# A change to a kernel

A Trainium2 kernel in raw Bass. Each change is traced through the code before it is run; then its result is given, and at the end why.

## The inputs

From the reference program:

~~~python
kernel_name = 'mk_seq_postln_d1_jaxref_r8_6f9bcb'
~~~

The reference program's inputs, by name, type and shape:

~~~text
L0_attn_x: float32 [4, 512, 256]
L0_attn_A_log: float32 [256, 16]
L0_attn_D: float32 [256]
L0_attn_W_x: float32 [96, 256]
L0_attn_W_dt: float32 [256, 64]
L0_attn_b_dt: float32 [256]
L0_ffn_router_w: float32 [256, 8]
L0_ffn_w1: float32 [8, 256, 1024]
L0_ffn_w2: float32 [8, 512, 256]
L0_ffn_w_gate: float32 [256, 1024]
L0_ffn_w_up: float32 [256, 1024]
L0_ffn_w_down: float32 [1024, 256]
~~~

## The kernel

This version passes the check below. Parts that the changes do not touch are left out, as marked.

~~~python
from contextlib import ExitStack
import numpy as np
import concourse.bass as bass
from concourse import mybir
P = 128
NB = 4
L = 512
T = NB * L
D = 256
DT = D // P
NS = 16
GC = P // NS
NG = D // GC
NQ = NG // 4
R = 64
XR = R + 2 * NS
TT = L // P
E = 8
INTER = 512
SI = 1024
NI = SI // P
NBLK = (2 * T) // P + E - 1
REGION = T
NLIST = E * REGION + P
TRASH = T
EPS = 1e-5
F32 = mybir.dt.float32
F32R = mybir.dt.float32r
BF16 = mybir.dt.bfloat16
I32 = mybir.dt.int32
# ... lines 31 to 33 left out
ds = bass.ds
# ... lines 35 to 51 left out
VECTOR_AT = {4: ["down0"], 6: ["turn0", "turn1"], 8: ["down1"], 12: ["back0", "back1"], 15: ["delta"],
             17: ["u0", "dx", "tokens"], 18: ["first"], 19: ["u1"], 22: ["second", "u2"], 23: ["ex"], 24: ["u3"],
# ... lines 54 to 56 left out
           27: ["g4"], 31: ["g6"]}
SHARED_ACT = {22: 0, 24: 1, 26: 2, 28: 3}
# ... lines 59 to 65 stand in the diff
        late = name.startswith(("down", "scatter")) or name == "landed"
        m = b + (1 if name in PREP_STEPS else -2 if late else -1)
        if not isinstance(b, int) or 0 <= m < NB:
# ... lines 69 to 79 left out
def uses(m, name):
    k = BANK[name]
    u = m + (-1 if name in PREP else 0 if name in TURN else 1)
    inside = not isinstance(u, int)
    prep, middle, turn = in_bank(k, PREP), in_bank(k, MIDDLE + DOWN), in_bank(k, TURN)
    if inside:
        before, there = (u + 1) * prep + (u - 1) * middle + u * turn, ORDER
    else:
        before = min(u + 1, NB) * prep + max(u - 1, 0) * middle + min(max(u, 0), NB) * turn
        there = ((PREP if u < NB - 1 else []) + (MIDDLE + DOWN if u > 0 else []) + (TURN if 0 <= u < NB else []))
    return before + in_bank(k, [n for n in ORDER[:ORDER.index(name)] if n in there]) + 1
PACK = [("wp", DT * XR), ("bcsel", 2 * P), ("bdt", DT), ("dpar", DT), ("alog", NG), ("ysel", 4 * 32),
        ("ident", P), ("lower", 2 * P), ("rw", DT * E), ("rev", E), ("region", E), ("expert", E), ("block", NBLK)]
COL = {}
for _name, _n in PACK:
    COL[_name] = (sum(n for _, n in COL.values()) if COL else 0, _n)
# ... lines 96 to 102 stand in the diff
        def at(name, shape, dt=F32, offset=None):
            size = int(np.prod(shape[1:])) * (2 if dt == BF16 else 4)
            if offset is None:
                offset = top[0]
                top[0] += (size + 31) // 32 * 32
            return nc.alloc_sbuf_tensor_at(name, shape, dt, offset=offset)
        def sem(name):
            return ctx.enter_context(nc.semaphore(name))
        pk = at("pack", [P, NPACK])
        def col(name, rows=P):
            o, n = COL[name]
            return pk[0:rows, o:o + n]
# ... lines 115 to 121 stand in the diff
        mhalf = at("mhalf", [P, TT])
# ... lines 123 to 130 stand in the diff
        key = at("key", [P, 2, TT, E])
        oh = at("oh", [P, 2, TT, E])
# ... lines 133 to 136 left out
        mx = at("mx", [P, 2, TT])
        kk = at("kk", [P, 2, TT])
# ... lines 139 to 148 stand in the diff
        btw_offset = top[0]
        btw = at("btw", [1, NBLK, E])
        btc = at("btc", [1, 8, NBLK])
        info = at("info", [1, 2, NBLK], I32)
        lgt = at("lgt", [2 * E, L], F32, btw_offset)
        rT_offset = top[0]
        rT = at("rT", [P, DT, L])
        xn4 = at("xn4", [P, TT, D])
# ... lines 157 to 181 left out
        wdt = at("wdt", [R, D])
        aneg = at("aneg", [P, NG])
        dp1 = at("dp1", [P, DT])
        end_scan = top[0]
        assert end_scan <= nc.sbuf_usable_end, (end_scan, nc.sbuf_usable_end)
        w1_bytes = 2 * DT * 2 * INTER * 4
        w1_offset = epoch - E // 2 * w1_bytes
        assert w1_offset == th_offset - NI * D * 4
# ... lines 190 to 206 stand in the diff
        fin_ve = at("fin_ve", [P, NB * TT])
        fin_rs = at("fin_rs", [P, NB * TT])
# ... lines 209 to 214 stand in the diff
        gate_p, up_p = [bank[0], bank[2]], [bank[1], bank[3]]
        xt_p, at_p, out_p = bank[4], bank[5], bank[6:8]
        packed = sem("packed")
        x_in = sem("x_in")
        sel_in = sem("sel_in")
# ... lines 220 to 226 stand in the diff
        drained = [sem(f"work_drained{k}") for k in range(3)]
        z_exp = sem("z_exp")
# ... lines 229 to 247 left out
        xn_out = sem("xn_out")
        xhi_ready = sem("xhi_ready")
# ... lines 250 to 256 stand in the diff
        info_ready = sem("info_ready")
        raw_in = [sem(f"raw_in{k}") for k in range(3)]
# ... lines 259 to 266 stand in the diff
        xbT_ready = sem("xbT_ready")
        gate_full = sem("gate_full")
        up_full = sem("up_full")
        sg_ready = sem("sg_ready")
        ab_ready = sem("ab_ready")
        at_full = sem("at_full")
# ... lines 273 to 280 stand in the diff
        info_step = sem("info_step")
        fin_ready = sem("fin_ready")
        last_ready = sem("last_ready")
        fin_out = sem("fin_out")
        block = ctx.enter_context(nc.Block())
# ... lines 286 to 300 left out
        def alone(eng):
            eng.sem_inc(passed, 1)
# ... lines 303 to 314 left out
        def _(pe):
# ... lines 316 to 470 left out
            def turn_rows(i, c):
                pe.wait_ge(rows_in[c % 4], 16 * i + 16 * (c // 4 + 1))
# ... lines 473 to 477 left out
            def up(i, c):
                expert = pe.value_load(info[0:1, 0, ds(i * 4 + c, 1)], min_val=0, max_val=E - 1)
                base = pe.snap((E - 1) * (2 * DT * 2 * INTER) - expert * (2 * DT * 2 * INTER))
                pe.wait_ge(lo_split, pe.snap(expert * DT + DT))
# ... lines 482 to 499 left out
            def down(i, c):
                expert = pe.value_load(info[0:1, 0, ds(i * 4 + c, 1)], min_val=0, max_val=E - 1)
                base = pe.snap(expert * (INTER // P * D))
                pe.wait_ge(aT_ready, 4 * i + c + 1)
                if c >= 2:
                    pe.wait_ge(ob_ready, 4 * i + c - 1)
# ... lines 506 to 509 left out
            pe.wait_ge(info_ready, 1)
# ... lines 511 to 525 left out
        def _(se):
            act_ = nc.scalar.activation
            def prep(m, name):
                if name == "dp":
                    w = filled(se, m, name)
                    act_(dps[:, :], w[0:XR, :], ACT.Copy).then_inc(drained[BANK[name]], 1)
                elif name in ("z0", "z1"):
                    dt = int(name[1])
                    if not (isinstance(m, int) and m == 0):
                        se.wait_ge(lo_ready, DT * m)
# ... lines 536 to 538 left out
                    act_(rel[:, dt, :], w[:, :], ACT.Relu, bias=bias).then_inc(drained[BANK[name]], 1)
                elif name == "log":
                    drain_of(se, m, "z1")
                    act_(lnt[:, :, :], lnt[:, :, :], ACT.Exp, scale=-1.0).then_inc(z_exp, 1)
                    se.wait_ge(z_exp, m + 1)
                    act_(lnt[:, :, :], lnt[:, :, :], ACT.Ln, bias=1.0).then_inc(z_log, 1)
                elif name in ("B", "C"):
                    w = filled(se, m, name)
                    if not (isinstance(m, int) and m < 2):
                        se.wait_ge(hc_ready, NG * (m - 1))
                    o = parity(se, m) * 2 * L + "BC".index(name) * L
                    act_(bc_flat[:, ds(o, L)], w[:, :], ACT.Copy).then_inc(drained[BANK[name]], 1)
                else:
                    i = int(name[2])
                    se.wait_ge((delta_ready, dx_ready)[i], m + 1)
                    if not (isinstance(m, int) and m == 0):
                        se.wait_ge(moved, 128 * m)
                    act_(hi[i][:, :, :], (rel, lnt)[i][:, :, :], ACT.Copy).then_inc(hi_ready, 1)
            def post(m, name):
                if name in ("turn0", "turn1"):
                    i = int(name[4])
                    se.wait_ge(rstd_ready, 2 * m + i + 1)
                    if xn_of(m) is xn4:
                        if i == 0:
                            se.wait_ge(xn_out, 16 * (m + 1))
                        if not (isinstance(m, int) and m == 0):
                            drain_of(se, m - 1, f"down{i}")
# ... lines 566 to 570 left out
                elif name in ("back0", "back1"):
                    dt = int(name[4])
                    w = filled(se, m, name)
                    act_(xhi[:, dt, :], w[:, :], ACT.Copy).then_inc(xhi_ready, 1)
                elif name == "logits":
                    w = filled(se, m, name)
                    act_(lgt[:, :], w[0:2 * E, :], ACT.Copy).then_inc(drained[BANK[name]], 1)
                elif name == "ex":
                    se.wait_ge(picked, m + 1)
                    act_(ex[:, :], gap[:, :], ACT.Exp).then_inc(ex_ready, 1)
# ... lines 581 to 588 stand in the diff
                    act_(th[:, i % 2, :], w[:, :], ACT.Tanh, scale=0.5).then_inc(drained[BANK[name]], 1)
            def batch(b, groups):
                for n in groups:
                    se.wait_ge(decay_in, NG * b + n + 1)
                    act_(da[n % 2][:, :], da[n % 2][:, :], ACT.Exp,
                         scale=aneg[:, n:n + 1]).then_inc(decay_ready, 1)
                    for m, name in side_steps(SCALAR_AT, b, n):
                        (prep if name in PREP_STEPS else post)(m, name)
                    if isinstance(b, int) and b == 0 and n in SHARED_ACT:
                        side, k = divmod(SHARED_ACT[n], DT)
                        se.wait_ge(shared_in, 16)
                        act_(wg_hi[:, side, k, :], wg_raw[:, side, k, :], ACT.Copy).then_inc(const_ready, 1)
            se.wait_ge(packed, 16)
            act_(aneg[:, :], col("alog"), ACT.Exp).then_inc(const_ready, 1)
            act_(rw[:, :, 0, :], col("rw").rearrange("p (k e) -> p k e", e=E), ACT.Copy).then_inc(const_ready, 1)
            act_(lower[:, :, :].rearrange("p k e -> p (k e)"), col("lower"), ACT.Copy).then_inc(const_ready, 1)
            se.wait_ge(sel_in, 16)
            act_(sel[:, :, :], sel_raw[:, :, :], ACT.Copy).then_inc(const_ready, 1)
            for name in ("dp", "z0", "z1"):
                prep(0, name)
            drain_of(se, 0, "z1")
            for dt in range(DT):
                act_(lnt[:, dt, :], lnt[:, dt, :], ACT.Exp, scale=-1.0).then_inc((first["exp"], z_exp)[dt], 1)
            for dt in range(DT):
                se.wait_ge((first["exp"], z_exp)[dt], 1)
                act_(lnt[:, dt, :], lnt[:, dt, :], ACT.Ln, bias=1.0).then_inc((first["log"], z_log)[dt], 1)
            for dt in range(DT):
                for i in range(2):
                    se.wait_ge(((first["delta"], first["dx"]), (delta_ready, dx_ready))[dt][i], 1)
                    act_(hi[i][:, dt, :], (rel, lnt)[i][:, dt, :],
                         ACT.Copy).then_inc((first["hi"], hi_ready)[dt], 1)
                prep(0, "BC"[dt])
            se.wait_ge(dconst, SCAN_DVE)
# ... lines 622 to 628 left out
            def split(j):
                se.wait_ge(raw_in[j % 3], 16 * (j // 3 + 1))
                if j in W1_FREE:
                    filled(se, NB - 1, W1_FREE[j])
                act_(w1[:, E - 1 - j // DT, 0, j % DT, :], w1_raw[:, j % 3, :], ACT.Copy).then_inc(hi_split, 1)
# ... lines 634 to 643 left out
            def rows(i, c):
                se.wait_ge(xt_full, 4 * i + c + 1)
                if c >= 2:
                    se.wait_ge(up_full, 4 * i + c - 1)
                act_(xbT[:, c % 2, 0, :, :].rearrange("p k t -> p (k t)"), xt_p[:, 0:D],
                     ACT.Copy).then_inc(xb_hi_ready, 1)
            def silu(i, c):
                se.wait_ge(gate_full, 4 * i + c + 1)
                if c >= 2:
                    se.wait_ge(ab_ready, 4 * i + c - 1)
# ... lines 654 to 664 stand in the diff
                split(j)
            silu(0, 0)
            def step(i, c):
                if c + 2 < NBLK:
                    rows(i, c + 2)
                if c + 1 < NBLK:
                    silu(i, c + 1)
                if c >= 1:
                    scale(i, c - 1)
            blocks(se, step)
            scale(0, NBLK - 1)
            for b in range(NB - 1):
# ... lines 677 to 683 stand in the diff
        def _(ve_):
            tt = nc.vector.tensor_tensor
            chain = {"k": 0}
            def prep(m, name):
                if name == "delta":
                    ve_.wait_ge(z_log, m + 1)
                    tt(out=rel[:, :, :], in0=rel[:, :, :], in1=lnt[:, :, :], op=ALU.add).then_inc(delta_ready, 1)
                elif name == "dx":
                    t0 = start(ve_, m)
# ... lines 693 to 695 left out
                    tt(out=lnt[:, :, :], in0=rel[:, :, :], in1=xT[:, :, ds(t0, L)], op=ALU.mult).then_inc(dx_ready, 1)
            def drive(b, n, bo):
# ... lines 698 to 702 left out
                tt(out=bx[:, n % 2, :], in0=dxp[n % 2][:, :], in1=bc_flat[:, ds(bo, L)],
                   op=ALU.mult).then_inc(bx_ready, 1)
            def scan(b, n):
# ... lines 706 to 709 left out
                nc.vector.tensor_tensor_scan(out=h[:, n % 4, :], data0=da[n % 2][:, :], data1=bx[:, n % 2, :],
                                             initial=0.0, op0=ALU.mult, op1=ALU.add).then_inc(scanned, 1)
            def take_y(b, dt):
                t0 = start(ve_, b)
                ve_.wait_ge(y_quads, NQ * b + 4 * dt + 4)
                nc.vector.scalar_tensor_tensor(out=rT[:, dt, :], in0=xT[:, dt, ds(t0, L)], scalar=dp1[:, dt:dt + 1],
                                               in1=yp[:, :], op0=ALU.mult, op1=ALU.add).then_inc(y_taken, 1)
            def post(m, name):
                def link(instr):
                    chain["k"] += 1
                    instr.then_inc(rt_step, 1)
                    ve_.wait_ge(rt_step, RT_STEPS * m + chain["k"])
# ... lines 722 to 736 left out
                elif name in ("back0", "back1"):
# ... lines 738 to 740 left out
                    tt(out=xlo[:, dt, :], in0=w[:, :], in1=xhi[:, dt, :].bitcast(F32),
                       op=ALU.subtract).then_inc(drained[BANK[name]], 1)
                elif name == "tokens":
# ... lines 744 to 747 left out
                    tt(out=lg[:, :, :], in0=lg[:, :, :], in1=parts[:, :, 1, :],
                       op=ALU.add).then_inc(drained[BANK[name]], 1)
                elif name in ("first", "second"):
# ... lines 751 to 758 left out
                    link(tt(out=oh[:, k], in0=per_expert(rev), in1=per_token(kk[:, k, :]), op=ALU.is_equal))
                    if k == 0:
                        link(nc.vector.scalar_tensor_tensor(
                            out=lg2[:, :, :], in0=oh[:, 0], scalar=-3e38, in1=lg[:, :, :],
                            op0=ALU.mult, op1=ALU.add))
                    else:
                        link(tt(out=gap[:, :], in0=mx[:, 1, :], in1=mx[:, 0, :], op=ALU.subtract))
                        tt(out=oh_b[:, :, :], in0=oh[:, 0], in1=oh[:, 1], op=ALU.add).then_inc(picked, 1)
# ... lines 767 to 774 stand in the diff
                    for t in range(TT):
                        link(tt(out=offs[:, t + 1, :], in0=offs[:, t, :], in1=tot[:, t, :], op=ALU.add))
                    tt(out=rk[:, :, :], in0=w[:, 0:TT * E].rearrange("p (t e) -> p t e", e=E),
                       in1=offs[:, 0:TT, :], op=ALU.add).then_inc(drained[BANK[name]], 1)
                    drain_of(ve_, m, name)
                    link(nc.vector.tensor_copy(offs[:, 0, :], offs[:, TT, :]))
# ... lines 781 to 795 stand in the diff
                    w = filled(ve_, m, name)
                    nc.vector.scalar_tensor_tensor(out=act[:, i, :], in0=th[:, i % 2, :], scalar=1.0, in1=w[:, :],
                                                   op0=ALU.add, op1=ALU.mult).then_inc(drained[BANK[name]], 1)
                    if i % 2 and not (isinstance(m, int) and m == NB - 1 and i < NI - 1):
                        drain_of(ve_, m, name)
                        tt(out=act[:, i, :], in0=act[:, i, :], in1=gh[:, i % 2, :],
                           op=ALU.mult).then_inc(gated_ready[1], 1)
                else:
# ... lines 804 to 809 left out
                    tt(out=x4 if last else gh[:, i, :], in0=w[:, :], in1=x4,
                       op=ALU.add).then_inc(drained[BANK[name]], 1)
            def batch(b, groups):
# ... lines 813 to 815 left out
                for n in groups:
# ... lines 817 to 827 left out
                    if isinstance(b, int) and b == 0 and n in SHARED_DVE:
                        side, k = divmod(SHARED_DVE[n], DT)
                        ve_.wait_ge(const_ready, SCAN_ACT + SHARED_DVE[n] + 1)
                        tt(out=wg_lo[:, side, k, :], in0=wg_raw[:, side, k, :],
                           in1=wg_hi[:, side, k, :].bitcast(F32), op=ALU.subtract).then_inc(dconst, 1)
            nc.vector.memset(mhalf[:, :], -0.5).then_inc(dconst, 1)
            nc.vector.memset(offs[:, 0, :], 0.0).then_inc(dconst, 1)
            nc.vector.memset(xn4[:, 0, :], 0.0).then_inc(dconst, 1)
            ve_.wait_ge(packed, 16)
            nc.vector.tensor_scalar_add(dp1[:, :], col("dpar"), 1.0).then_inc(dconst, 1)
            ve_.wait_ge(const_ready, 2)
            nc.vector.tensor_scalar_mul(aneg[:, :], aneg[:, :], -1.0).then_inc(dconst, 1)
            tt(out=rw[:, :, 1, :], in0=col("rw").rearrange("p (k e) -> p k e", e=E),
               in1=rw[:, :, 0, :].bitcast(F32), op=ALU.subtract).then_inc(dconst, 1)
            ve_.wait_ge(x_in, 16)
            for dt in range(DT):
                ve_.wait_ge((first["log"], z_log)[dt], 1)
                tt(out=rel[:, dt, :], in0=rel[:, dt, :], in1=lnt[:, dt, :],
                   op=ALU.add).then_inc((first["delta"], delta_ready)[dt], 1)
                ve_.wait_ge((first["delta"], delta_ready)[dt], 1)
                tt(out=lnt[:, dt, :], in0=rel[:, dt, :], in1=xT[:, dt, 0:L],
                   op=ALU.mult).then_inc((first["dx"], dx_ready)[dt], 1)
                for i in range(2):
# ... lines 851 to 853 left out
                    tt(out=lo[i][:, dt, :], in0=(rel, lnt)[i][:, dt, :], in1=hi[i][:, dt, :].bitcast(F32),
                       op=ALU.subtract).then_inc((first["lo"], lo_ready)[dt], 1)
# ... lines 856 to 868 left out
            def split(j):
                ve_.wait_ge(hi_split, j + 1)
                at_ = w1[:, E - 1 - j // DT, :, j % DT, :]
                tt(out=at_[:, 1, :], in0=w1_raw[:, j % 3, :], in1=at_[:, 0, :].bitcast(F32),
                   op=ALU.subtract).then_inc(lo_split, 1)
# ... lines 874 to 882 left out
            def link(instr):
                blk["k"] += 1
                instr.then_inc(info_step, 1)
                ve_.wait_ge(info_step, blk["k"])
            def by_expert(ap):
                return ap.unsqueeze(1).to_broadcast([1, NBLK, E])
            def by_block(ap):
                return ap.unsqueeze(2).to_broadcast([1, NBLK, E])
            number, expert = col("block", 1), col("expert", 1)
            link(nc.vector.tensor_scalar_add(cnti[:, 0, :], offs[0:1, 0, :], float(P - 1)))
            link(nc.vector.tensor_single_scalar(cnti[:, 1, :], cnti[:, 0, :], 7, op=ALU.arith_shift_right))
            link(nc.vector.tensor_copy(cnt[:, 0, :], cnti[:, 1, :]))
            link(nc.vector.memset(cnt[:, 1, :], 1.0))
            link(nc.vector.tensor_tensor_scan(out=cnt[:, 2, :], data0=cnt[:, 1, :], data1=cnt[:, 0, :],
                                              initial=0.0, op0=ALU.mult, op1=ALU.add))
            link(tt(out=cnt[:, 3, :], in0=cnt[:, 2, :], in1=cnt[:, 0, :], op=ALU.subtract))
            link(tt(out=btw[:, :, :], in0=by_block(number), in1=by_expert(cnt[:, 2, :]), op=ALU.is_ge))
            link(nc.vector.tensor_reduce(out=btc[:, 0, :], in_=btw[:, :, :], axis=AX, op=ALU.add))
            link(nc.vector.tensor_scalar(out=btc[:, 1, :], in0=btc[:, 0, :], scalar1=float(E), scalar2=None,
                                         op0=ALU.is_lt))
            link(nc.vector.tensor_scalar(out=btc[:, 2, :], in0=btc[:, 0, :], scalar1=float(E - 1), scalar2=None,
                                         op0=ALU.min))
            link(tt(out=btw[:, :, :], in0=by_expert(expert), in1=by_block(btc[:, 2, :]), op=ALU.is_equal))
            link(tt(out=btw[:, :, :], in0=btw[:, :, :], in1=by_expert(cnt[:, 3, :]), op=ALU.mult))
            link(nc.vector.tensor_reduce(out=btc[:, 3, :], in_=btw[:, :, :], axis=AX, op=ALU.add))
            link(tt(out=btc[:, 4, :], in0=number, in1=btc[:, 3, :], op=ALU.subtract))
            link(nc.vector.tensor_scalar(out=btc[:, 5, :], in0=btc[:, 4, :], scalar1=float(P),
                                         scalar2=-float(E * REGION), op0=ALU.mult, op1=ALU.add))
            link(nc.vector.scalar_tensor_tensor(out=btc[:, 6, :], in0=btc[:, 2, :], scalar=float(REGION),
                                                in1=btc[:, 5, :], op0=ALU.mult, op1=ALU.add))
            link(tt(out=btc[:, 7, :], in0=btc[:, 6, :], in1=btc[:, 1, :], op=ALU.mult))
            link(nc.vector.tensor_copy(info[:, 0, :], btc[:, 2, :]))
            nc.vector.tensor_scalar_add(info[:, 1, :], btc[:, 7, :], float(E * REGION)).then_inc(info_ready, 1)
            for j in (8, 9):
                split(j)
            post(NB - 1, "down0")
            for j in (10, 11):
                split(j)
            post(NB - 1, "down1")
            def rows_lo(i, c):
                ve_.wait_ge(xb_hi_ready, 4 * i + c + 1)
                at_ = xbT[:, c % 2, :, :, :].rearrange("p s k t -> p s (k t)")
                tt(out=at_[:, 1, :], in0=xt_p[:, 0:D], in1=at_[:, 0, :].bitcast(F32),
                   op=ALU.subtract).then_inc(xbT_ready, 1)
            def gated(i, c):
# ... lines 928 to 931 left out
                tt(out=ab[:, c % 2, :], in0=up_p[c % 2][:, :], in1=sg[:, c % 2, :], op=ALU.mult).then_inc(ab_ready, 1)
# ... lines 933 to 937 left out
            rows_lo(0, 0)
# ... lines 939 to 945 stand in the diff
                    rows_lo(i, c + 2)
                if c + 1 < NBLK:
# ... lines 948 to 957 stand in the diff
                    s = nc.vector.bn_aggr(fin_mv[:, b * TT + t, :], fin_bn[:, b * TT + t, :])
                s.then_inc(stats, 1)
# ... lines 960 to 966 stand in the diff
        @block.gpsimd
        def _(po):
            def rstd_of(lo_, hi_, done, k, buffers):
                r = slice(lo_, hi_)
                mv, ve, mhalf, rstd, nbias = buffers
                var, mean = mv[:, r, 1:2].squeeze(2), mv[:, r, 0:1].squeeze(2)
                alone(po)
                po.tensor_scalar(out=ve[:, r], in0=var, scalar1=EPS, scalar2=None, op0=ALU.add).then_inc(rs_step, 1)
# ... lines 975 to 977 left out
                po.tensor_scalar(out=nbias[:, r], in0=mean, scalar1=-1.0, scalar2=None,
                                 op0=ALU.mult).then_inc(rs_step, 1)
                po.wait_ge(rs_step, 2 * k + 2 + own)
                alone(po)
                po.tensor_tensor(out=nbias[:, r], in0=nbias[:, r], in1=rstd[:, r], op=ALU.mult).then_inc(done, 1)
            def prep(m, name):
# ... lines 984 to 987 left out
                po.tensor_tensor(out=lo[i][:, :, :], in0=(rel, lnt)[i][:, :, :], in1=hi[i][:, :, :].bitcast(F32),
                                 op=ALU.subtract).then_inc(lo_ready, 1)
            def post(m, name):
# ... lines 991 to 994 left out
                elif name[0] == "g":
                    i = int(name[1:])
                    drain_of(po, m, f"u{i}")
                    alone(po)
                    po.tensor_tensor(out=act[:, i, :], in0=act[:, i, :], in1=gh[:, i % 2, :],
                                     op=ALU.mult).then_inc(gated_ready[i % 2], 1)
                elif name == "landed":
                    po.wait_ge(scattered, 128 * (m + 1))
# ... lines 1003 to 1011 stand in the diff
                co = parity(po, b) * 2 * L + L
                if not isinstance(co, int):
                    co = po.snap(co)
                for n in groups:
# ... lines 1016 to 1018 left out
                    if not (isinstance(b, int) and NG * b + n < 8):
                        po.wait_ge(y_quads, NQ * b + (n - 8) // 4 + 1)
                    alone(po)
                    po.tensor_tensor(out=hc[:, n % 8, :], in0=h[:, n % 4, :], in1=bc_flat[:, ds(co, L)],
                                     op=ALU.mult).then_inc(hc_ready, 1)
# ... lines 1024 to 1029 stand in the diff
            po.wait_ge(padded, 16)
            for b in range(1, NB - 1):
# ... lines 1032 to 1039 left out
            for j in range(2 * TT):
                if j == 0:
# ... lines 1042 to 1073 stand in the diff
                rstd_of(b * TT, (b + 1) * TT, fin_rstd, 2 * NB + b, (fin_mv, fin_ve, fin_half, fin_rs, fin_nb))
        @block.sync
        def _(sp):
            sp.dma_start(pk[:, :], A["pack"]).then_inc(packed, 16)
# ... lines 1078 to 1084 stand in the diff
                    sp.wait_ge(drive_in, NG * (m - 1))
                    alone(sp)
                for i in range(2):
                    sp.wait_ge(lo_ready, DT * m + i + 1)
                    alone(sp)
                    for side, src in ((0, hi[i]), (1, lo[i])):
                        for up_ in range(2):
                            to = slice(64 * (up_ ^ side), 64 * (up_ ^ side) + 64)
                            dst = hl[i][to, ds(par, 1), up_::2, :].rearrange("p a c l -> p (a c) l")
# ... lines 1094 to 1097 left out
            def store(m, name):
                dst = rows_of((xn_d, acc_d)[name == "down1"], m)
# ... lines 1100 to 1104 left out
                sp.dma_start(dst, src).then_inc((xn_out, sums_out)[name == "down1"], 16)
            for dt in range(DT):
                for i in range(2):
                    sp.wait_ge((first["lo"], lo_ready)[dt], i + 1)
                    for side, src in ((0, hi[i]), (1, lo[i])):
                        for up_ in range(2):
                            to = slice(64 * (up_ ^ side), 64 * (up_ ^ side) + 64)
# ... lines 1112 to 1114 left out
            for b in range(1, NB):
                sp.wait_ge(x_in, 16 * b)
                sp.dma_start(xT[:, :, b * L:(b + 1) * L], A["xT"][:, :, b * L:(b + 1) * L]).then_inc(x_in, 16)
            sp.dma_start(wg_raw[:, :, :, :], A["wgu"]).then_inc(shared_in, 16)
# ... lines 1119 to 1125 stand in the diff
                store(b - 1, "turn1")
                moves(b + 1)
                store(b - 1, "down1")
            store(NB - 2, "turn1")
            def load_piece(j):
                if j >= 3:
                    sp.wait_ge(lo_split, j - 2)
# ... lines 1133 to 1150 stand in the diff
            store(NB - 1, "turn1")
            load_piece(3)
# ... lines 1153 to 1155 left out
            sp.dma_start(w2[:, :, :, :], A["w2"]).then_inc(w2_in, 16)
            for j in range(7, 13):
                load_piece(j)
# ... lines 1159 to 1183 stand in the diff
                else:
                    sp.wait_ge(last_ready, 1)
                sp.dma_start(out[b * L:(b + 1) * L, :].rearrange("(t p) d -> p t d", p=P),
                             fin_o[:, b, :, :]).then_inc(fin_out, 16)
            sp.wait_ge(fin_out, 16 * NB)
def kernel(**inputs):
# ... lines 1190 to 1201 left out
        "rw": tiles(np.asarray(inputs["L0_ffn_router_w"])).reshape(P, -1),
    }
    row = np.arange(P)
# ... lines 1205 to 1209 left out
    for j in range(8):
        sel[:, j, :] = (row[:, None] % 64) == (GC * j + chan)[None, :]
    bcsel = np.zeros((P, 2, P), np.float32)
# ... lines 1213 to 1216 left out
    parts["ysel"] = ysel.reshape(P, -1)
    parts["ident"] = np.eye(P, dtype=np.float32)
    parts["lower"] = np.concatenate([np.triu(np.ones((P, P), np.float32), 1), np.ones((P, P), np.float32)], axis=1)
# ... lines 1220 to 1227 stand in the diff
        "wdt": np.ascontiguousarray(w_dt.T),
        "sel": sel,
        "wgu": np.ascontiguousarray(np.stack([tiles(np.asarray(inputs["L0_ffn_w_gate"])),
                                              tiles(np.asarray(inputs["L0_ffn_w_up"]))], axis=1)),
# ... lines 1232 to 1238 stand in the diff
    args = {n: nc.dram_tensor(f"in_{n}", a.shape, mybir.dt.from_np(a.dtype), kind="ExternalInput").ap()
            for n, a in arrays.items()}
    out = nc.dram_tensor("out", (T, D), F32, kind="ExternalOutput").ap()
# ... lines 1242 to 1244 left out
~~~

## The check

Each version is built for the chip and then run in the instruction-level simulator with its race detector on. The run must end, and the outputs must be finite and agree with the reference within bounds. A version can fail by a data race, a semaphore race, a deadlock, NaN or inf, wrong values, a read of memory that it has not written, or a refusal by the build. The simulator fills memory that was never written with NaN and refuses most reads of bytes that still belong to an earlier tile.

## Change 1, to the kernel above

~~~diff
--- before.py
+++ after.py
@@ -59,7 +59,7 @@
 SHARED_DVE = {23: 0, 25: 1, 27: 2, 29: 3}
 LAST_QUAD_AT = 2
 Y1_AT, Y0_AT = 2, 22
-RT_STEPS = 30
+RT_STEPS = 26
 PREP_STEPS = PREP + ["log", "delta", "dx", "hi0", "hi1", "lo0", "lo1"]
 def side_steps(table, b, n):
     for name in table.get(n, ()):
@@ -96,7 +96,8 @@
 NPACK = sum(n for _, n in PACK)
 def program(nc, A, out):
     xn_d = nc.dram_tensor("xn_rows", [T + P, D], F32).ap()
-    acc_d = nc.dram_tensor("acc_rows", [T + P, D], F32).ap()
+    acc_d = nc.dram_tensor("acc_rows", [T, D], F32).ap()
+    pair_d = nc.dram_tensor("pair_rows", [2 * T + P, D], F32).ap()
     list_d = nc.dram_tensor("slot_list", [NLIST, 2], I32).ap()
     with ExitStack() as ctx:
         top = [(nc.sbuf_base + 63) // 64 * 64]
@@ -115,7 +116,7 @@
         ident = col("ident")
         rev, region = col("rev"), col("region")
         lower = at("lower", [P, 2, P], BF16)
-        tok = at("tok", [P, T // P], I32)
+        ent = at("ent", [P, 2, T // P, 2], I32)
         bn = at("bn", [P, TT, 6])
         mv = at("mv", [P, TT, 2])
         ve = at("ve", [P, TT])
@@ -123,8 +124,7 @@
         rstd = at("rstd", [P, TT])
         nbias = at("nbias", [P, TT])
         offs = at("offs", [P, TT + 1, E])
-        lst_rows = at("lst_rows", [P, 4, 2], I32)
-        lst = at("lst", [P, 4, 2], I32)
+        lst = at("lst", [P, 8, 2], I32)
         lg = at("lg", [P, TT, E])
         lg2 = at("lg2", [P, TT, E])
         eq = at("eq", [P, 2, TT, E])
@@ -139,10 +139,9 @@
         gap = at("gap", [P, TT])
         ex = at("ex", [P, TT])
         den = at("den", [P, TT])
-        sc = at("sc", [P, 2, TT])
+        sc = at("sc", [P, 2, T // P])
         posf = at("posf", [P, 2, TT])
         pos = at("pos", [P, 2, TT], I32)
-        ent = at("ent", [P, 2, TT, 2], I32)
         rw = at("rw", [P, DT, 2, E], F32R)
         cnt = at("cnt", [1, 5, E])
         cnti = at("cnti", [1, 2, E], I32)
@@ -190,17 +189,19 @@
         w1 = at("w1", [P, E, 2, DT, 2 * INTER], F32R, w1_offset)
         top[0] = epoch + E // 2 * w1_bytes
         w2 = at("w2", [P, E, INTER // P, D])
+        raw_offset = top[0]
         w1_raw = at("w1_raw", [P, 3, 2 * INTER])
         ab_offset = top[0]
         ab = at("ab", [P, 2, INTER])
-        ob = at("ob", [P, 2, D])
+        ob = at("ob", [P, 4, D])
         assert top[0] <= nc.sbuf_usable_end
         xb = at("xb", [P, 4, D], F32, rT_offset)
         sg = at("sg", [P, 2, INTER], F32, rT_offset + 4 * D * 4)
         xbT = at("xbT", [P, 2, 2, DT, P], F32R, rT_offset + 8 * D * 4)
         aT = at("aT", [P, 2, INTER], F32, rT_offset + 12 * D * 4)
         top[0] = w1_offset
-        fin = at("fin", [P, NB, TT, D])
+        fin_late = at("fin_late", [P, TT, D])
+        fin_p = at("fin_p", [P, 2, NB, TT, D])
         fin_o = at("fin_o", [P, NB, TT, D])
         fin_bn = at("fin_bn", [P, NB * TT, 6])
         fin_mv = at("fin_mv", [P, NB * TT, 2])
@@ -209,6 +210,7 @@
         fin_nb = at("fin_nb", [P, NB * TT])
         fin_half = at("fin_half", [P, NB * TT])
         assert top[0] <= w1_offset + E * w1_bytes
+        fin_early = nc.alloc_sbuf_tensor_at("fin_early", [P, NB - 1, TT, D], F32, offset=raw_offset)
         xn_last = nc.alloc_sbuf_tensor_at("xn_last", [P, TT, D], F32, offset=ab_offset)
         bank = [ctx.enter_context(nc.psum_tensor(f"bank{k}", [P, L], F32)) for k in range(8)]
         da, dxp, yp, work = bank[0:2], bank[2:4], bank[4], bank[5:8]
@@ -220,7 +222,7 @@
         wdt_in = sem("wdt_in")
         shared_in = sem("shared_in")
         down_in = sem("down_in")
-        tok_in = sem("tok_in")
+        ent_in = sem("ent_in")
         const_ready = sem("const_ready")
         dconst = sem("dconst")
         full = [sem(f"work_full{k}") for k in range(3)]
@@ -250,7 +252,7 @@
         picked = sem("picked")
         ex_ready = sem("ex_ready")
         rt_step = sem("rt_step")
-        ent_ready = sem("ent_ready")
+        pos_ready = sem("pos_ready")
         scattered = sem("scattered")
         gated_ready = [sem("gated_even_ready"), sem("gated_odd_ready")]
         sums_out = sem("sums_out")
@@ -259,8 +261,7 @@
         hi_split = sem("hi_split")
         lo_split = sem("lo_split")
         w2_in = sem("w2_in")
-        row_list_in = [sem(f"row_list_in{k}") for k in range(4)]
-        list_in = [sem(f"list_in{k}") for k in range(4)]
+        list_in = [sem(f"list_in{k}") for k in range(8)]
         rows_in = [sem(f"rows_in{k}") for k in range(4)]
         xt_full = sem("xt_full")
         xb_hi_ready = sem("xb_hi_ready")
@@ -273,8 +274,11 @@
         aT_ready = sem("aT_ready")
         out_full = sem("out_full")
         ob_ready = sem("ob_ready")
-        added = sem("added")
+        put = [sem(f"put{k}") for k in range(4)]
         fin_in = [sem(f"fin_in{k}") for k in range(NB)]
+        pair_in = [[sem(f"pair{k}_in{b}") for b in range(NB)] for k in range(2)]
+        first_added = sem("first_added")
+        both_added = sem("both_added")
         fin_rstd = sem("fin_rstd")
         padded = sem("padded")
         passed = sem("passed")
@@ -581,8 +585,8 @@
                 else:
                     i = int(name[1:])
                     w = filled(se, m, name)
-                    if i == 0:
-                        se.wait_ge(sums_out, 16 * (m + 1))
+                    if i == 0 and m > 0:
+                        se.wait_ge(sums_out, 16 * m)
                     if i >= 2:
                         se.wait_ge(gated_ready[i % 2], NI // 2 * m + i // 2)
                     act_(gh[:, i % 2, :], w[:, :], ACT.Copy, scale=0.5)
@@ -654,11 +658,9 @@
                 act_(sg[:, c % 2, :], gate_p[c % 2][:, :], ACT.Silu).then_inc(sg_ready, 1)
             def scale(i, c):
                 se.wait_ge(out_full, 4 * i + c + 1)
-                se.wait_ge(list_in[c % 4], 16 * i + 16 * (c // 4 + 1))
-                if c >= 2:
-                    se.wait_ge(added, 16 * (4 * i + c - 1))
-                act_(ob[:, c % 2, :], out_p[c % 2][:, 0:D], ACT.Copy,
-                     scale=lst[:, c % 4, 1:2].bitcast(F32)).then_inc(ob_ready, 1)
+                if 4 * i + c >= 4:
+                    se.wait_ge(put[c % 4], 16 * ((4 * i + c) // 4))
+                act_(ob[:, c % 4, :], out_p[c % 2][:, 0:D], ACT.Copy).then_inc(ob_ready, 1)
             rows(0, 0)
             rows(0, 1)
             for j in range(12, DT * E):
@@ -677,7 +679,7 @@
                 se.wait_ge(fin_rstd, b + 1)
                 for t in range(TT):
                     j = b * TT + t
-                    a = act_(fin_o[:, b, t, :], fin[:, b, t, :], ACT.Identity,
+                    a = act_(fin_o[:, b, t, :], fin_p[:, 1, b, t, :], ACT.Identity,
                              bias=fin_nb[:, j:j + 1], scale=fin_rs[:, j:j + 1])
                 a.then_inc(fin_ready, 1)
         @block.vector
@@ -767,8 +769,9 @@
                 elif name == "ex":
                     ve_.wait_ge(ex_ready, m + 1)
                     link(nc.vector.tensor_scalar_add(den[:, :], ex[:, :], 1.0))
-                    link(nc.vector.reciprocal(sc[:, 0, :], den[:, :]))
-                    link(tt(out=sc[:, 1, :], in0=ex[:, :], in1=sc[:, 0, :], op=ALU.mult))
+                    mt = slice(m * TT, (m + 1) * TT)
+                    link(nc.vector.reciprocal(sc[:, 0, mt], den[:, :]))
+                    link(tt(out=sc[:, 1, mt], in0=ex[:, :], in1=sc[:, 0, mt], op=ALU.mult))
                 elif name == "ranks":
                     w = filled(ve_, m, name)
                     tot = w[:, TT * E:2 * TT * E].rearrange("p (t e) -> p t e", e=E)
@@ -781,15 +784,11 @@
                     link(tt(out=rk2[:, :, :], in0=rk[:, :, :], in1=per_expert(region), op=ALU.add))
                 elif name in ("rows0", "rows1"):
                     k = int(name[4])
-                    t0 = m * TT if isinstance(m, int) else ve_.snap(m * TT)
                     link(tt(out=pr[:, k], in0=oh[:, k], in1=rk2[:, :, :], op=ALU.mult))
                     link(nc.vector.tensor_reduce(out=posf[:, k, :], in_=pr[:, k], axis=AX, op=ALU.add))
-                    link(nc.vector.tensor_copy(ent[:, k, :, 1:2].bitcast(F32), sc[:, k, :].unsqueeze(2)))
-                    alone(ve_)
-                    link(nc.vector.tensor_copy(ent[:, k, :, 0:1], tok[:, ds(t0, TT)].unsqueeze(2)))
                     if k == 1:
                         assert chain["k"] == RT_STEPS, chain
-                        nc.vector.tensor_copy(pos[:, :, :], posf[:, :, :]).then_inc(ent_ready, 1)
+                        nc.vector.tensor_copy(pos[:, :, :], posf[:, :, :]).then_inc(pos_ready, 1)
                 elif name[0] == "u":
                     i = int(name[1:])
                     drain_of(ve_, m, f"g{i}")
@@ -939,7 +938,7 @@
             rows_lo(0, 1)
             for j in range(12, DT * E):
                 split(j)
-            ve_.wait_ge(sums_out, 16 * (NB + 1))
+            ve_.wait_ge(sums_out, 16 * NB)
             gated(0, 0)
             def step(i, c):
                 if c + 2 < NBLK:
@@ -948,10 +947,25 @@
                     gated(i, c + 1)
                 turned(i, c)
             blocks(ve_, step)
+            def combine(b, k):
+                ve_.wait_ge(pair_in[k][b], 16)
+                if k == 0:
+                    ve_.wait_ge(fin_in[b], 16)
+                else:
+                    ve_.wait_ge(first_added, b + 1)
+                base = fin_early[:, b, :, :] if b < NB - 1 else fin_late[:, :, :]
+                for t in range(TT):
+                    j = b * TT + t
+                    s = nc.vector.scalar_tensor_tensor(
+                        out=fin_p[:, k, b, t, :], in0=fin_p[:, k, b, t, :], scalar=sc[:, k, j:j + 1],
+                        in1=fin_p[:, 0, b, t, :] if k else base[:, t, :], op0=ALU.mult, op1=ALU.add)
+                s.then_inc((first_added, both_added)[k], 1)
             for b in range(NB):
-                ve_.wait_ge(fin_in[b], 16)
+                combine(b, 0)
+                combine(b, 1)
+                ve_.wait_ge(both_added, b + 1)
                 for t in range(TT):
-                    s = nc.vector.bn_stats(fin_bn[:, b * TT + t, :], fin[:, b, t, :])
+                    s = nc.vector.bn_stats(fin_bn[:, b * TT + t, :], fin_p[:, 1, b, t, :])
                 s.then_inc(bn_step, 1)
                 ve_.wait_ge(bn_step, 2 * NB + b + 1)
                 for t in range(TT):
@@ -960,7 +974,7 @@
             ve_.wait_ge(fin_rstd, NB)
             for t in range(TT):
                 j = (NB - 1) * TT + t
-                s = nc.vector.tensor_scalar(out=fin_o[:, NB - 1, t, :], in0=fin[:, NB - 1, t, :],
+                s = nc.vector.tensor_scalar(out=fin_o[:, NB - 1, t, :], in0=fin_p[:, 1, NB - 1, t, :],
                                             scalar1=fin_rs[:, j:j + 1], scalar2=fin_nb[:, j:j + 1],
                                             op0=ALU.mult, op1=ALU.add)
             s.then_inc(last_ready, 1)
@@ -1003,9 +1017,9 @@
                     alone(po)
                 else:
                     k, t = divmod(int(name[7:]), TT)
-                    po.wait_ge(ent_ready, m + 1)
+                    po.wait_ge(pos_ready, m + 1)
                     alone(po)
-                    po.indirect_dma_start(out=list_d, in_=ent[:, k, t, :], in_offset=None,
+                    po.indirect_dma_start(out=list_d, in_=ent[:, k, m * TT + t, :], in_offset=None,
                                           out_offset=bass.IndirectOffsetOnAxis(ap=pos[:, k, t:t + 1], axis=0)
                                           ).then_inc(scattered, 16)
             def batch(b, groups):
@@ -1024,6 +1038,7 @@
                     for m, name in side_steps(POOL_AT, b, n):
                         (prep if name in PREP_STEPS else post)(m, name)
             po.wait_ge(dconst, 3)
+            po.wait_ge(ent_in, 16)
             batch(0, FIRST)
             batch(0, SECOND)
             batch(1, FIRST)
@@ -1042,32 +1057,31 @@
                     post(NB - 1, "g6")
                 post(NB - 1, f"scatter{j}")
             def gather(i, c):
-                po.wait_ge(row_list_in[c % 4], 16 * i + 16 * (c // 4 + 1))
+                n = 4 * i + c
+                po.wait_ge(list_in[n % 8], 16 * (n // 8 + 1))
                 if c >= 4:
                     po.wait_ge(xt_full, 4 * i + c - 3)
                 alone(po)
                 po.indirect_dma_start(out=xb[:, c % 4, :], out_offset=None, in_=xn_d,
-                                      in_offset=bass.IndirectOffsetOnAxis(ap=lst_rows[:, c % 4, 0:1], axis=0)
+                                      in_offset=bass.IndirectOffsetOnAxis(ap=lst[:, n % 8, 0:1], axis=0)
                                       ).then_inc(rows_in[c % 4], 16)
-            def add(i, c):
-                po.wait_ge(ob_ready, 4 * i + c + 1)
-                if c >= 1:
-                    po.wait_ge(added, 16 * (4 * i + c))
+            def put_rows(i, c):
+                n = 4 * i + c
+                po.wait_ge(ob_ready, n + 1)
                 alone(po)
-                po.indirect_dma_start(out=acc_d, in_=ob[:, c % 2, :], in_offset=None, compute_op=ALU.add,
-                                      out_offset=bass.IndirectOffsetOnAxis(ap=lst[:, c % 4, 0:1], axis=0)
-                                      ).then_inc(added, 16)
+                po.indirect_dma_start(out=pair_d, in_=ob[:, n % 4, :], in_offset=None,
+                                      out_offset=bass.IndirectOffsetOnAxis(ap=lst[:, n % 8, 1:2], axis=0)
+                                      ).then_inc(put[n % 4], 16)
             po.wait_ge(xn_out, 16 * (NB + 1))
             for c in range(4):
                 gather(0, c)
-            po.wait_ge(sums_out, 16 * (NB + 1))
             def step(i, c):
                 if c + 4 < NBLK:
                     gather(i, c + 4)
                 if c >= 1:
-                    add(i, c - 1)
+                    put_rows(i, c - 1)
             blocks(po, step)
-            add(0, NBLK - 1)
+            put_rows(0, NBLK - 1)
             po.memset(fin_half[:, :], -0.5).then_inc(rs_step, 1)
             for b in range(NB):
                 po.wait_ge(stats, 2 * NB + b + 1)
@@ -1078,7 +1092,7 @@
             sp.dma_start(xT[:, :, 0:L], A["xT"][:, :, 0:L]).then_inc(x_in, 16)
             sp.dma_start(wdt[:, :], A["wdt"]).then_inc(wdt_in, 16)
             sp.dma_start(sel_raw[:, :, :], A["sel"]).then_inc(sel_in, 16)
-            sp.dma_start(tok[:, :], A["tok"]).then_inc(tok_in, 16)
+            sp.dma_start(ent[:, :, :, :], A["ent"]).then_inc(ent_in, 16)
             def moves(m):
                 par = parity(sp, m)
                 if not (isinstance(m, int) and m < 2):
@@ -1119,7 +1133,6 @@
             sp.dma_start(list_d, A["list"]).then_inc(padded, 16)
             sp.wait_ge(dconst, 3)
             sp.dma_start(xn_d[T:T + P, :], xn4[:, 0, :]).then_inc(xn_out, 16)
-            sp.dma_start(acc_d[T:T + P, :], xn4[:, 0, :]).then_inc(sums_out, 16)
             sp.dma_start(wd[:, :, :], A["wd"]).then_inc(down_in, 16)
             moves(1)
             for b in range(1, NB - 1):
@@ -1133,18 +1146,12 @@
                 sp.dma_start(w1_raw[:, j % 3, :], A["w1"][:, j // DT, j % DT, :]).then_inc(raw_in[j % 3], 16)
             def list_row(i, c):
                 return sp.value_load(info[0:1, 1, ds(i * 4 + c, 1)], min_val=0, max_val=NLIST - P)
-            def fetch_rows(i, c):
+            def fetch(i, c):
+                n = 4 * i + c
                 row = list_row(i, c)
-                if c >= 4:
-                    sp.wait_ge(rows_in[c % 4], 16 * i + 16 * (c // 4))
-                    alone(sp)
-                sp.dma_start(lst_rows[:, c % 4, :], list_d[ds(row, P), :]).then_inc(row_list_in[c % 4], 16)
-            def fetch(i, c):
-                row = list_row(i, c)
-                if c >= 4:
-                    sp.wait_ge(added, 16 * (4 * i + c - 3))
-                    alone(sp)
-                sp.dma_start(lst[:, c % 4, :], list_d[ds(row, P), :]).then_inc(list_in[c % 4], 16)
+                if n >= 8:
+                    sp.wait_ge(put[n % 4], 16 * ((n - 8) // 4 + 1))
+                sp.dma_start(lst[:, n % 8, :], list_d[ds(row, P), :]).then_inc(list_in[n % 8], 16)
             sp.wait_ge(y_taken, DT * NB)
             for j in range(3):
                 load_piece(j)
@@ -1159,25 +1166,35 @@
             sp.wait_ge(info_ready, 1)
             sp.wait_ge(scattered, 128 * NB)
             for c in range(4):
-                fetch_rows(0, c)
+                fetch(0, c)
                 if c == 1:
                     load_piece(13)
             load_piece(14)
             store(NB - 1, "down1")
             load_piece(15)
-            for c in range(4):
-                fetch(0, c)
-            fetch_rows(0, 4)
+            fetch(0, 4)
+            fetch(0, 5)
+            def load_sums(b, dst):
+                sp.dma_start(dst, acc_d[b * L:(b + 1) * L, :].rearrange("(t p) d -> p t d", p=P)).then_inc(fin_in[b], 16)
+            def load_pair(b, k):
+                rows = pair_d[k * T + b * L:k * T + (b + 1) * L, :]
+                sp.dma_start(fin_p[:, k, b, :, :], rows.rearrange("(t p) d -> p t d", p=P)).then_inc(pair_in[k][b], 16)
             def step(i, c):
-                if c + 5 < NBLK:
-                    fetch_rows(i, c + 5)
-                if c >= 1 and c + 3 < NBLK:
-                    fetch(i, c + 3)
+                if c + 6 < NBLK:
+                    fetch(i, c + 6)
+                if i == 0 and c == 7:
+                    sp.wait_ge(lo_split, DT * E)
+                    sp.wait_ge(sums_out, 16 * NB)
+                    for b in range(NB - 1):
+                        load_sums(b, fin_early[:, b, :, :])
             blocks(sp, step)
-            sp.wait_ge(added, 16 * NBLK)
+            for k in range(4):
+                sp.wait_ge(put[k], 16 * len(range(k, NBLK, 4)))
             for b in range(NB):
-                sp.dma_start(fin[:, b, :, :],
-                             acc_d[b * L:(b + 1) * L, :].rearrange("(t p) d -> p t d", p=P)).then_inc(fin_in[b], 16)
+                load_pair(b, 0)
+                load_pair(b, 1)
+                if b == 0:
+                    load_sums(NB - 1, fin_late[:, :, :])
             for b in range(NB):
                 if b < NB - 1:
                     sp.wait_ge(fin_ready, b + 1)
@@ -1220,8 +1237,9 @@
     for name, v in (("rev", E - np.arange(E)), ("region", REGION * np.arange(E)), ("expert", np.arange(E)),
                     ("block", np.arange(NBLK))):
         parts[name] = np.tile(v.astype(np.float32), (P, 1))
-    slots = np.zeros((NLIST, 2), np.int32)
-    slots[:, 0] = TRASH + np.arange(NLIST) % P
+    slots = np.stack([TRASH + np.arange(NLIST) % P, 2 * T + np.arange(NLIST) % P], axis=1).astype(np.int32)
+    token = row[:, None] + P * np.arange(T // P)[None, :]
+    entries = np.stack([np.stack([token, token + k * T], axis=-1) for k in range(2)], axis=1).astype(np.int32)
     arrays = {
         "pack": np.ascontiguousarray(np.concatenate([parts[n] for n, _ in PACK], axis=1)),
         "xT": tiles(x.reshape(T, D).T),
@@ -1232,7 +1250,7 @@
         "wd": tiles(np.asarray(inputs["L0_ffn_w_down"])),
         "w1": np.ascontiguousarray(np.asarray(inputs["L0_ffn_w1"]).reshape(E, DT, P, 2 * INTER).transpose(2, 0, 1, 3)),
         "w2": np.ascontiguousarray(np.asarray(inputs["L0_ffn_w2"]).reshape(E, INTER // P, P, D).transpose(2, 0, 1, 3)),
-        "tok": np.ascontiguousarray((row[:, None] + P * np.arange(T // P)[None, :]).astype(np.int32)),
+        "ent": np.ascontiguousarray(entries),
         "list": slots,
     }
     nc = _bacc.Bacc("TRN2", target_bir_lowering=False, num_devices=1)
~~~

### Trace

1. Hunks in order.
   - `RT_STEPS` 30 to 26.
   - `acc_d` shrinks to `[T, D]`; new `pair_d` `[2T+P, D]`.
   - `tok` becomes `ent` `[P,2,16,2]`; `lst_rows` goes and `lst` has 8 slots.
   - `sc` becomes `[P,2,16]`; the old `ent` goes.
   - `raw_offset` is added and `ob` has 4 slots. `fin` becomes `fin_late`, `fin_p` and `fin_early`.
   - Semaphores: `tok_in` to `ent_in`, `ent_ready` to `pos_ready`, `list_in` 8, no `row_list_in`, `added` to `put[4]`, plus `pair_in`, `first_added`, `both_added`.
   - Scalar: the `g0` wait, `scale`, the final read. Vector: `ex`, `rows0/1`, the `sums_out` wait, `combine`, the final reads.
   - Pool: scatter source, `ent_in` wait, `gather`, `put_rows`.
   - Sync: `ent` load, one fewer `sums_out` DMA, `fetch`, `load_sums`, `load_pair`. Host: `slots`, `entries`.

2. RT chain. Each of `rows0` and `rows1` loses two `link` calls, four in all: 30 - 4 = 26. `ex` keeps three. The assert before `pos` holds.

3. Is `pos` overwritten while batch m-1's scatter still reads it? The old code wrote `ent`, with the same readers, before `pos`, and only the `rt_step` waits of the `link` calls are removed between. Whatever guarded the old `ent` write precedes the present `pos` write on the in-order Vector queue. The guard itself passes through `landed` and left-out lines.

4. `ent`. Host: `token = p + 128*j`, the pair is `(token, token + k*T)`, stacked to `[P,2,16,2]`. The scatter takes `ent[:, k, m*TT + t, :]`, at most j = 15. Pool waits `ent_in` 16 before batch 0. No printed line waits on the old `tok_in`; any unseen use of that name cannot be judged.

5. `sums_out`. The trash-row DMA is gone, so four stores give 64. `g0` for m waits 16*m, which is the store of m-1; m = 0 needs none. Vector waits 64 before `gated`, where the old count was 80 with the extra 16. The store of m cannot run before `g0` of m, so no wait is met early by another increment. `acc_d[T:]` has no reader left, since accumulation into it is removed.

6. Lists, NBLK = 32 + 7 = 39. `fetch` n = 0..5 comes first, then n = c+6. For n = 8 the wait is `put[0] >= 16`, put 0. For n = 20, `put[0] >= 16*4` covers puts 0, 4, 8, 12; 12 = n-8. For n = 38, `put[2] >= 16*8` covers 2..30; 30 = n-8. Put n-8 follows its gather through `rows_in`, `xt_full`, the matmuls and `ob_ready`, so both columns of the slot are free. `gather` waits `list_in[n%8] >= 16*(n//8+1)`; n = 38 gives 80, the fifth fetch in slot 6. `put_rows` runs on the same queue after that wait.
   The `alone(sp)` after the wait is gone. `load_piece` shows a wait directly followed by a DMA on this queue, so the wait still precedes the issue.

7. `ob`. `scale` n waits `put[n%4] >= 16*(n//4)`: n = 4 waits 16; n = 38 waits 144, nine puts 2..34. Put n waits `ob_ready` n+1. At most one put per semaphore is in flight, so partial increments cannot mix, as the Trainium skill's DMA page warns they can when two share one. Final waits: 160, 160, 160, 144 for k = 0..3; counts 10, 10, 10, 9.

8. Deadlock? Gather c+4 needs fetch c+4, which needs put c-4, issued in an earlier Pool step. Sync's `load_piece(13)` sits after fetch 1 and waits `lo_split` 11; Vector does splits 10 and 11 before `rows_lo(0,0)`. `load_piece(15)` waits 13, that is split 12, which follows `rows_lo(0,1)` and needs only fetches 0 and 1, already issued. At c = 7, `lo_split` 16 needs pieces already queued. No cycle in the printed order.

9. Memory overlays. `fin_early` is 3*4*256*4 = 12288 bytes at `raw_offset`; `w1_raw` is 3*1024*4 = 12288. It ends exactly at `ab_offset`. Its load waits `lo_split` 16, and each low split waited `hi_split`, so both readers are done. `xn_last` is 4096 bytes and `ab` is 4096, so `ob` is not under it. `fin_late` plus `fin_p` plus `fin_o` is 4096 + 32768 + 16384 = 53248 of 131072; these loads follow all puts, hence all matmuls on `w1`. `sc` lies below `rT_offset`, before the later overlays. `ob` adds 2048 bytes; the total cannot be formed from the printed lines.

10. `combine`. For b = 0, k = 0: `pair_in[0][0]` 16 and `fin_in[0]` 16, then in place `fin_p0*sc0 + base`. For k = 1 it waits `first_added` 1, on the last of four in-order instructions, then `fin_p1*sc1 + fin_p0`. `both_added` covers `bn_stats`. b = 3 uses `fin_late`, loaded after b = 0's pairs. Index j = b*4+t holds token 128j+p on partition p, as `sc[:, k, mt]` was written, by Vector under linked waits. All inputs are fp32 SBUF starting at partition 0, so one quadrant. Scalar's read follows `stats` and then `fin_rstd`.

11. Are the `pair_d` writes distinct? Each token's slot k has its own row, so all 2T rows are written before `load_pair`. Padding rows are `2T + n%128`; a block starts at a multiple of 128, so inside one DMA they are unique. Across blocks they repeat: trailing unused blocks all take the list at `E*REGION` and write rows 2T..2T+127. The old adds were chained by `wait_ge(added, ...)`; the new put n+1 does not wait for put n. The Trainium skill's DMA page says two DMAs on one queue are not ordered in their writes. So two writes of the same trash rows can be in flight.
    Does that spoil a value? Those rows are never loaded: `load_pair` stops at 2T. Unused blocks gather zero rows, so their bytes agree. Values are safe. Whether the detector reports it depends on how it resolves indirect targets. The eight scatters per batch into `list_d` are likewise in flight together under one wait of 128, so a whole-tensor reading of an indirect output is not what it applies to unordered scatters; but those rows are distinct, which leaves an exact-row reading open.

12. Semaphores: a net gain of about 13; the printed list leaves the total under the 256 on the core, of which some are reserved, as far as it can be seen.

13. Weighing. Counts, overlays, weights and queue order all close. The one open exposure is the overlap of padding rows between unordered puts, a possible data race if target rows are compared exactly. It cannot alter the output. The riskiest new buffer access, `fin_early` over `w1_raw`, closes with `sp.wait_ge(lo_split, DT * E)`. The forecast is a pass, with a data race on the trash rows as the main alternative.

Verdict before the run: it passes the check (chance of passing: 70 in 100).

### Result

The version failed with a data race.

~~~text
RaceCondition: Single-core race (core 0)
WRITE(pair_rows) without proper synchronization with prior op WRITE(pair_rows) that updates put0 to 160, but this WRITE only waited on put0 >= 144. Both are SDMA packets (numbered per (queue, engine) ring, over the whole run, in the order their producers registered them): prior is packet #107 on SWDGE queue 0 (qPoolDynamic) engine 0; current is packet #108 on SWDGE queue 0 (qPoolDynamic) engine 0: same ring (engine 0), but no packet from #107 up to (not including) #108 carries DMB or WB, and a bit on the later packet itself orders nothing before it. Remedy: DMB or WB on the earlier packet (or  [cut]
Prior Instruction I-10857 :  PL DMACopy out=[dt.float32@pair_rows_set:[[256, 4224], [1, 256]]] in=[dt.float32@ob_118_set:[[1024, 128], [1, 256]], dt.int32@lst_59_set+9:[[16, 128], [1, 1]], R[Pool_last_index_10855]] queue=qPoolDynamic mode=Copy oob_is_err=True cce_op=AluOpType.bypass single_packet=False ant_dge_precooked=False  update:S[put0]+=16
Current Instruction I-10862 :  PL DMACopy out=[dt.float32@pair_rows_set:[[256, 4224], [1, 256]]] in=[dt.float32@ob_118_set+256:[[1024, 128], [1, 256]], dt.int32@lst_59_set+11:[[16, 128], [1, 1]], R[Pool_last_index_10860]] queue=qPoolDynamic mode=Copy oob_is_err=True cce_op=AluOpType.bypass single_packet=False ant_dge_precooked=False  update:S[put1]+=16
~~~

## Trying a fix

Step 11 found it: `put0` reaching 160 is put 36, and the current write is put 37, whose `ob` and `lst` offsets are slots 1 and 5. Put 37 has only the 144. Waiting for the previous put covers every repeated padding row. The message is cut in its remedy.

~~~diff
--- before.py
+++ after.py
@@ -1069,4 +1069,6 @@
                 n = 4 * i + c
                 po.wait_ge(ob_ready, n + 1)
+                if n >= 1:
+                    po.wait_ge(put[(n - 1) % 4], 16 * ((n - 1) // 4 + 1))
                 alone(po)
                 po.indirect_dma_start(out=pair_d, in_=ob[:, n % 4, :], in_offset=None,
~~~

Put 37 now waits for `put[0]` at 160, and every put follows the one before it, so all `pair_d` writes are ordered. The awaited put is already issued on the Pool queue, so no cycle arises. The next increment of each awaited semaphore comes from a later put, after the wait. No memory or semaphore is added. The risk left is a second fault in the final loads or `combine`, which steps 9 and 10 found closed. Chance of passing: 85 in 100.

The patched version passed the check.

The pass confirms that ordering neighbouring puts clears the race; it was not run on a chip. It cures the fault with more order than needed: every put after the first waits for its neighbour, although only puts with common padding rows need that. The overlap of up to four puts, part of what `put[4]` and the four `ob` slots allowed, is given up. The other place is `slots` with the list of unused blocks, giving padding its own rows.

## Why change 1 failed

The rule that decides the case is that a later packet's write on one ring is not ordered after an earlier packet's write. The message states it, and so does the Trainium skill's DMA page. Buffer reuse in `scale` reaches back only four puts. Before the change, `po.wait_ge(added, ...)` chained every add into `acc_d`. The message prints no rows; that puts 36 and 37 share padding rows is inferred from `slots` and the list of unused blocks, and how many blocks are unused depends on the routing.

By the code a chip is unharmed. `load_pair` stops at 2T, and both writers store zeros, computed from the zeroed rows at `TRASH`. Only the checker objects.

The trace in hindsight. Step 11 had the missing order and the common trash rows. Step 13 then weighed them down: "It cannot alter the output". That bears on the values, but the check fails any unordered overlap of two DMAs' writes.

Step 11 also held evidence on resolution. `scattered` is one semaphore with one wait of 128 over eight scatters in the passing kernel, so unordered indirect writes to distinct rows are accepted. The message adds to this: puts before 36 also did not wait for their neighbours, and the first pair reported is 36 and 37. The likely reading is that rows are compared, and then equal rows must be reported. The pass of the patched version, which only orders the puts, fits that reading but does not prove it.

The other counts hold: waits of 160, 160, 160 and 144, 12288 bytes on both sides of the overlay, and 13 more semaphores. Step 3 left the guard on `pos` to left-out lines, and no fault there was shown.

To carry over. When a change removes the wait that chained indirect writes, compute the target rows of all the DMAs that are now unordered with each other, padding and unused blocks included. An unordered overlap of such writes fails this check even if the rows are never read and the bytes are equal.
